# Conditioned block: normalised gated MLP, quantised down projection, per-batch adapter

A Trainium2 kernel in raw Bass, and a series of changes to it. Each change is traced through the code, then its result is given.

The kernel walks 4096 rows of `x` in eight chunks of 512, the first and last unrolled and the six between in a loop of three passes. For each chunk the sync engine loads `xn`, Activation squares it, Pool computes `rstd`, the rows are scaled, and the tensor engine transposes them into PSUM banks from which `xh` and `xl` are split. The up products, the gated activation, the quantised down product and the residual then form `x1`, while the weight deltas are summed on the side; a second phase runs the per-batch adapter layers from `x1`. Every engine has its own stream, and counting semaphores such as `x_in`, `x_squared`, `x_rstd`, `x_scaled`, `ta_full` and `ta_freed` order them. `xn` is a single buffer, so `load_x` waits on `ta_full` until the previous chunk has been transposed.

## The inputs

The reference program's inputs, by name, type and shape:

~~~text
x: float32 [4, 1024, 512]
cond_256: float32 [4, 128]
L0_cond_norm_w: float32 [512, 128]
L0_cond_up_w: float32 [4096, 512]
L0_cond_down_w: float32 [512, 2048]
L1_cond_Wd: float32 [128, 512]
L1_cond_bd: float32 [128]
L1_cond_Wu: float32 [512, 128]
L1_cond_bu: float32 [512]
L1_cond_Wdd: float32 [65536, 128]
L1_cond_bdd: float32 [65536]
L1_cond_Wdu: float32 [65536, 128]
L1_cond_bdu: float32 [65536]
~~~

## The kernel

This version passes the check below. Parts that the changes do not touch are left out, as marked.

~~~python
from contextlib import ExitStack
import concourse.bass as bass
from concourse import mybir
F32 = mybir.dt.float32
F16 = mybir.dt.float16
BF16 = mybir.dt.bfloat16
I32 = mybir.dt.int32
ALU = mybir.AluOpType
ACT = mybir.ActivationFunctionType
AX = mybir.AxisListType
RMAX = bass.bass_isa.ReduceOp.max
P = 128
ROUND = 1.5 * 2.0 ** 23
DELTA_SCALE = 0.1
EPS = 1e-6
COND_BITS = 14
X_BITS = 9
W_BITS = 14
def conditioned_block(nc, x, cond, norm_w, up_w, down_w, Wd, bd, Wu, bu, Wdd, bdd, Wdu, bdu, out):
    NB, L, D = x.shape
    C = cond.shape[1]
    FF = down_w.shape[1]
    BN = Wd.shape[0]
    N = NB * L
    CH = 512
    NCH = N // CH
    TT = CH // P
    KD = D // P
    FT = FF // P
    HB = C // 32
    HALF = CH // 2
    assert C == P and BN == P and D == CH and L == 2 * CH and NB == 4 and FT == 16 and TT == 4 and KD == 4
    xt = x.rearrange("b l d -> (b l) d")
    ot = out.rearrange("b l d -> (b l) d")
    x1_dram = nc.dram_tensor("x1_scratch", (N, D), F32, kind="Internal").ap()
    def rows(ap, c):
        return ap[bass.ds(c * CH, CH), :].rearrange("(t p) d -> p t d", p=P)
    with ExitStack() as ctx:
        def sb(name, shape, dt):
            return ctx.enter_context(nc.sbuf_tensor(name, shape, dt))
        def sem(name):
            return ctx.enter_context(nc.semaphore(name))
# ... lines 43 to 55 left out
        xl = x_halves[:, :, 1]
        xn = sb("xn", [P, TT, D], F32)
        xr = sb("xr", [P, 2, D], F32)
        g = sb("g", [P, 2, CH], F32)
# ... lines 60 to 65 left out
        dsum = sb("dsum", [P, 16, 16], F32)
        identf = sb("identf", [P, P], F32)
        identb = sb("identb", [P, P], BF16)
        ones = sb("ones", [P, P], F32)
# ... lines 70 to 99 left out
        bank = [ctx.enter_context(nc.psum_tensor(f"bank{i}", [P, 512], F32)) for i in range(8)]
        GATE, VAL = [bank[0], bank[1]], [bank[2], bank[3]]
        Y, HY, TA, TB = bank[4:8]
        def upn(jj, i):
            o = (jj % 3) * 1024 + i * 512
            return qreg[:, o:o + 512]
        def piece(p):
            o = 3072 + (p % 2) * 512
            return qreg[:, o:o + 512]
        def piece_q(p):
            return s_bc[:, :].bitcast(BF16)[:, (p % 2) * 512:(p % 2 + 1) * 512]
        def down_rows(dt):
            o = (4, 8, 12, 8)[dt]
            return h[:, o:o + 4, :].rearrange("p a b -> p (a b)")
        base = [s_bc[:, :], xr[:, 0, :], piece(0), piece(1)]
        def w_bank(jj):
            return (GATE[1], VAL[1]) if jj == 1 else (Y, TB)
        def x_bank(c, k):
            return (TA, GATE[0], VAL[0], HY)[k] if isinstance(c, int) and c < 0 else TA
        x1_buf = [xn, x_split[:, 0, :].rearrange("p (t d) -> p t d", t=TT)]
        x1T = w_hi_reg[:, 0:2 * KD * CH].rearrange("p (a k t) -> p a k t", a=2, k=KD)
        out_buf = w_hi_reg[:, 2 * KD * CH:].rearrange("p (a t d) -> p a t d", a=2, t=TT)
        down_T = w_lo_reg[:, 0:2 * CH].rearrange("p (a t) -> p a t", a=2)
        wd_now = nat_r[:, :, :, :].rearrange("p k a m -> p (k a m)")[:, 0:KD * BN].rearrange(
            "p (k n) -> p k n", k=KD)
        bu_bc = nat[:, 0, 0, :]
        x1_bank = [GATE[0], VAL[0], GATE[1], VAL[1]]
        up_bank = [HY, TB, Y, TB]
        last_bank = [TA, Y]
        cond_rep = xr[0:NB, 0, :]
        def leading(ap):
            return ap.bitcast(BF16)[:, 1::2]
        ident_ready, consts_ready = sem("ident_ready"), sem("consts_ready")
        small_in, base_in, cond_in = sem("small_in"), sem("base_in"), sem("cond_in")
        setup_pe, setup_act, setup_dve, setup_pool = (sem(n) for n in ("setup_pe", "setup_act", "setup_dve", "setup_pool"))
        desc_done, cond_spread, cond_turned, cond_copied, cond_ready, sc_copied = (sem(n) for n in ("desc_done", "cond_spread", "cond_turned", "cond_copied", "cond_ready", "sc_copied"))
        upn_in = [sem(f"upn_in{i}") for i in range(3)]
        w_squared, w_expd, w_scaled, w_turned = sem("w_squared"), sem("w_expd"), sem("w_scaled"), sem("w_turned")
        w_hi_done, w_lo_done = sem("w_hi_done"), sem("w_lo_done")
        rows_in, rows_summed = sem("rows_in"), sem("rows_summed")
        piece_in = [sem(f"piece_in{i}") for i in range(2)]
        piece_biased, piece_quant, mean_step, cond_abs_done, base_done, gelu_loaded = (sem(n) for n in (
            "piece_biased", "piece_quant", "mean_step", "cond_abs_done", "base_done", "gelu_loaded"))
        x_in, x_squared, ms_done, x_rstd, x_scaled = sem("x_in"), sem("x_squared"), sem("ms_done"), sem("x_rstd"), sem("x_scaled")
        ta_full, ta_freed, x_hi_done = sem("ta_full"), sem("ta_freed"), sem("x_hi_done")
        gate_full, val_full, gelu_done, h_done, abs_done, max_done = (sem(n) for n in (
            "gate_full", "val_full", "gelu_done", "h_done", "abs_done", "max_done"))
        absrun_turned, max_read, scale_step, s_turned, s_bc_done = (sem(n) for n in (
            "absrun_turned", "max_read", "scale_step", "s_turned", "s_bc_done"))
        h_scaled, q_done = sem("h_scaled"), sem("q_done")
        nat_in = [sem(f"nat_in{i}") for i in range(2)]
        nat_turned, nat_split, nat_split_rest, delta_mm, delta_sum, delta_read, delta_out = (sem(n) for n in (
            "nat_turned", "nat_split", "nat_split_rest", "delta_mm", "delta_sum", "delta_read", "delta_out"))
        xr_in = [sem(f"xr_in{i}") for i in range(2)]
        x1_out = [sem(f"x1_out{i}") for i in range(2)]
        y_full, y_done = sem("y_full"), sem("y_done")
        bu_in, bd_in = sem("bu_in"), sem("bd_in")
        x1_in = [sem(f"x1_in{i}") for i in range(2)]
        x1_turned, x1T_done = sem("x1_turned"), sem("x1T_done")
        round_added, q_done_act = sem("round_added"), sem("q_done_act")
        wd_copied, x1_biased, down_full, relu_done, up_full, up_done = (sem(n) for n in (
            "wd_copied", "x1_biased", "down_full", "relu_done", "up_full", "up_done"))
        out_done = [sem(f"out_done{i}") for i in range(2)]
        TA_BASE = KD
        TA_MEAN = TA_BASE + 2 + KD - 1
        TA_PIECE = TA_MEAN + 2
        TA0 = TA_PIECE + FT // 2
        def squares_in(c, j):
            return [t for t, a in enumerate((0, 0, 1, 1) if is_first(c) else (2, 3, 4, 5)) if a == j]
        def scalings_in(c, j):
            return [t for t, a in enumerate((2, 2, 3, 3) if is_first(c) else (7, 7, 8, 8)) if a == j]
        def turn_in(c, j):
            k = j - (4 if is_first(c) else 10)
            return [k] if 0 <= k < KD else []
        def mean_slot(c):
            return 1 if is_first(c) else 5
        def is_first(c):
            return isinstance(c, int) and c == 0
        def ta_x(c, k):
            if isinstance(c, int) and c < 0:
                return k
            if is_first(c):
                return TA_BASE + 2 + k + (k == KD - 1)
            return TA0 + KD * (c - 1) + k
        block = ctx.enter_context(nc.Block())
        def chunks(eng, run):
            run(0, 0, 0)
            with eng.Fori(0, NCH // 2 - 1) as i:
                run(2 * i + 1, 1, i + 1)
                run(2 * i + 2, 0, i + 1)
            run(NCH - 1, 1, None)
        @block.sync
        def _(sp):
            def load_x(c):
                if not is_first(c):
                    sp.wait_ge(ta_full, ta_x(c - 2, KD - 1) + 1)
                sp.dma_start(xn[:, :, :], rows(xt, c)).then_inc(x_in, 16)
            def load_up(jj):
                if jj >= 3:
                    sp.wait_ge(w_turned, 2 * (jj - 2))
                for i in range(2):
                    r = (jj + FT * i) * P
                    sp.dma_start(upn(jj, i), up_w[r:r + P, :]).then_inc(upn_in[jj % 3], 16)
            def load_rows(dt):
                if dt == 3:
                    sp.wait_ge(rows_summed, 4)
                sp.dma_start(down_rows(dt), down_w[dt * P:(dt + 1) * P, :]).then_inc(rows_in, 16)
            def load_pieces(i):
                for p in (2 * i, 2 * i + 1):
                    if i == 0 and p == 0:
                        sp.wait_ge(ta_full, TA_BASE + 2)
                    if i > 0:
                        sp.wait_ge(piece_quant, 4 * (i - 1) + 3 + p % 2)
                    dt, fb = p // 4, p % 4
                    sp.dma_start(piece(p), down_w[dt * P:(dt + 1) * P, fb * 512:(fb + 1) * 512]).then_inc(piece_in[p % 2], 16)
            def load_nat(c, j, stored=None):
                i = j // 2
                if j % 2 == 0:
                    src = Wdd[bass.ds((4 * c + i // 2) * 4 * D, 4 * D), :].rearrange(
                        "(q k r e) h -> k q r (e h)", q=4, k=KD, e=4)
                    for kk in range(2):
                        if kk == 1 and stored is not None:
                            sp.wait_ge(*stored)
                        sp.dma_start(nat[:, 0, kk, :], src[2 * (i % 2) + kk]).then_inc(nat_in[0], 16)
                else:
                    src = Wdu[bass.ds((FT * c + 2 * i) * 4 * BN, 2 * 4 * BN), :].rearrange(
                        "(a p e) h -> p a (e h)", a=2, e=4)
                    sp.dma_start(nat[:, 1, :, :], src).then_inc(nat_in[1], 16)
            def load_xr(c, t):
                if t >= 2:
                    sp.wait_ge(x1_out[t % 2], 16 * (2 * c + 1))
                sp.dma_start(xr[:, t % 2, :], xt[bass.ds(c * CH + t * P, P), :]).then_inc(xr_in[t % 2], 16)
            def store_x1(c, t):
                sp.wait_ge(y_done, TT * c + t + 1)
                sp.dma_start(x1_dram[bass.ds(c * CH + t * P, P), :], xr[:, t % 2, :]).then_inc(x1_out[t % 2], 16)
            def load_x1(c, par):
                sp.dma_start(x1_buf[par][:, :, :], rows(x1_dram, c)).then_inc(x1_in[par], 16)
            def load_next_x1(c, par):
                sp.wait_ge(x1_biased, TT * (c + 1))
                load_x1(c + 2, par)
            def store_out(c, par):
                sp.wait_ge(up_done, TT * (c + 1))
                sp.dma_start(rows(ot, c), out_buf[:, par, :, :]).then_inc(out_done[par], 16)
            def run(c, par, b):
                first, last = is_first(c), b is None
                for j in range(FT):
                    if first and j < FT - 4:
                        load_up(j + 4)
                    if not last and not first and j == 1:
                        load_x(c + 1)
                    if last and j == 4:
                        sp.wait_ge(ta_full, ta_x(c - 1, KD - 1) + 1)
                        load_x1(0, 0)
                        sp.wait_ge(val_full, FT * c)
                        load_x1(1, 1)
                    if not (last and j >= FT - 3):
                        sp.wait_ge(nat_turned, FT * c + j + 2)
                        if j < FT - 3:
                            load_nat(c, j + 3)
                        else:
                            stored = {FT - 3: (x1_out[0], 32 * c), FT - 1: (x1_out[1], 32 * c)}.get(j)
                            load_nat(c + 1, j + 3 - FT, None if first else stored)
                    if first and j == 4:
                        load_rows(3)
                        load_pieces(0)
                    if first and 7 <= j < 14:
                        load_pieces(j - 6)
                    if not first:
                        if j in (7, 8):
                            load_xr(c - 1, j - 7)
                        if 10 <= j < 10 + TT:
                            store_x1(c - 1, j - 10)
                        if j in (11, 12):
                            load_xr(c - 1, j - 9)
            sp.dma_start(cond_rows[:, :], cond).then_inc(cond_in, 16)
            sp.dma_start(g[:, 0, :].rearrange("p (k c) -> p k c", k=KD),
                         norm_w.rearrange("(k p) c -> p k c", p=P)).then_inc(small_in, 16)
            load_x(0)
            load_up(0)
            load_up(1)
            load_nat(0, 0)
            load_up(2)
            load_nat(0, 1)
            load_rows(0)
            sp.dma_start(base[0], Wd).then_inc(base_in, 16)
            sp.wait_ge(cond_turned, 1)
            sp.dma_start(base[1], bdd.rearrange("(n d) -> n d", d=D)).then_inc(base_in, 16)
            sp.dma_start(base[2].rearrange("p (k n) -> p k n", k=KD),
                         Wu.rearrange("(k p) n -> p k n", p=P)).then_inc(base_in, 16)
            sp.dma_start(base[3].rearrange("p (k n) -> p k n", k=KD),
                         bdu.rearrange("(k p n) -> p k n", p=P, n=BN)).then_inc(base_in, 16)
            with nc.allow_non_contiguous_dma(reason="128 words, once"):
                sp.dma_start(bdc[:, :], bd.rearrange("(n a) -> n a", a=1)).then_inc(bd_in, 16)
            load_rows(1)
            load_rows(2)
            load_up(3)
            sp.wait_ge(nat_turned, 1)
            load_nat(0, 2)
            load_x(1)
            chunks(sp, run)
            c = NCH - 1
            for t in range(2):
                sp.wait_ge(x1_out[t], 32 * c)
                load_xr(c, t)
            sp.wait_ge(nat_turned, FT * NCH - 1)
            sp.dma_start(bu_bc, bu.rearrange("(a d) -> a d", a=1).to_broadcast([P, D])).then_inc(bu_in, 16)
            for par in range(2):
                load_next_x1(par, par)
            for par in range(2):
                store_out(par, par)
            for t in range(TT):
                store_x1(c, t)
# ... lines 312 to 326 left out
        def _(pool):
            pool.memset(identf[:, :], 0.0).then_inc(ident_ready, 1)
            pool.memset(identb[:, :], 0.0).then_inc(ident_ready, 1)
            pool.wait_ge(ident_ready, 2)
            for m in (identf, identb):
                pool.affine_select(out=m[:, :], in_=m[:, :], compare_op=ALU.not_equal, fill=1.0, base=0,
                                   pattern=[[-1, P]], channel_multiplier=1).then_inc(ident_ready, 1)
            pool.memset(ones[:, :], 1.0).then_inc(consts_ready, 1)
            pool.memset(mhalf[:, :], -0.5).then_inc(consts_ready, 1)
            pool.memset(cond_diag[:, :, :, :, :], 0.0).then_inc(consts_ready, 1)
            pool.wait_ge(consts_ready, 3)
            def norm_x(n):
                pool.wait_ge(ms_done, n + 1)
                pool.tensor_tensor(rstd[:, :], ss[:, :], mhalf[:, :], ALU.pow).then_inc(x_rstd, 1)
            def split_nat(c, j):
                ty, n = j % 2, FT * c + j
                pool.wait_ge(nat_turned, n + 1)
                if not (is_first(c) and j == 0):
                    pool.wait_ge(delta_mm, n)
                t, r = (x.rearrange("p k a m -> p (k a m)") for x in (natT[:, ty, :, :, :], nat_r))
                pool.tensor_tensor(r, t, leading(t), ALU.subtract).then_inc(nat_split, 1)
                pool.wait_ge(nat_split, 2 * n + 1)
                r, b3 = (x[:, 0, :, :].rearrange("p a m -> p (a m)") for x in (nat_r, nat_b3))
                pool.tensor_tensor(b3, r, leading(r), ALU.subtract).then_inc(nat_split, 1)
                if is_first(c):
                    r, b3 = (x[:, 1, :, :].rearrange("p a m -> p (a m)") for x in (nat_r, nat_b3))
                    pool.tensor_tensor(b3, r, leading(r), ALU.subtract).then_inc(nat_split_rest, 1)
            def run(c, par, b):
                first, last = is_first(c), b is None
                for j in range(FT):
                    if j == mean_slot(c) + 1 and not last:
                        norm_x(c + 1)
                    if j < FT - 1:
                        split_nat(c, j + 1)
                    elif not last:
                        split_nat(c + 1, 0)
            pool.wait_ge(setup_dve, 3)
            pool.wait_ge(cond_abs_done, 2)
            pool.partition_all_reduce(allmax[:, :], absmax[:, :], P, RMAX).then_inc(setup_pool, 1)
            norm_x(0)
            split_nat(0, 0)
            chunks(pool, run)
            pool.wait_ge(delta_out, 4 * NCH)
            pool.wait_ge(bu_in, 16)
            def batch(b):
                if not is_first(b):
                    pool.wait_ge(down_full, 2 * b)
                pool.tensor_copy(wd_now,
                                 wd_all[:, :, bass.ds(b, 1), :].rearrange("p k b n -> p k (b n)")).then_inc(wd_copied, 1)
                for par in range(2):
                    c = 2 * b + par
                    pool.wait_ge(x1_turned, KD * (c + 1))
                    if not is_first(b):
                        pool.wait_ge(out_done[par], 16 * b)
                    for t in range(TT):
                        pool.tensor_tensor(out_buf[:, par, t, :], x1_buf[par][:, t, :], bu_bc,
                                           ALU.add).then_inc(x1_biased, 1)
            batch(0)
            with pool.Fori(1, NB) as b:
                batch(b)
        @block.scalar
        def _(act):
            def square_x(n, par, t):
                if t == 0:
                    act.wait_ge(x_in, 16 * (n + 1))
                    if not is_first(n):
                        act.wait_ge(x_rstd, n)
                act.activation(xl[:, par, t, :].bitcast(BF16), xn[:, t, :], ACT.Square, accum_out=ss[:, t:t + 1]).then_inc(x_squared, 1)
            def scale_x(n, t):
                if t == 0:
                    act.wait_ge(x_rstd, n + 1)
                act.activation(xn[:, t, :], xn[:, t, :], ACT.Copy, scale=rstd[:, t:t + 1]).then_inc(x_scaled, 1)
            def x_hi(c, par, k):
                if k == 0:
                    act.wait_ge(sc_copied, c + 2)
                act.wait_ge(ta_full, ta_x(c, k) + 1)
                act.activation(xh[:, par, k, :], x_bank(c, k)[:, :], ACT.Copy, scale=sc_now[:, k:k + 1]).then_inc(x_hi_done, 1)
            def w_square(jj):
                act.wait_ge(upn_in[jj % 3], 32 * (jj // 3 + 1))
                for i in range(2):
                    m = 2 * jj + i
                    if m > 0:
                        act.wait_ge(w_squared, m)
                    act.activation(xr[:, 1, :], upn(jj, i), ACT.Square, accum_out=wss[:, m:m + 1]).then_inc(w_squared, 1)
            def w_hi_half(jj):
                for i in range(2):
                    m, ft = 2 * jj + i, jj + FT * i
                    act.wait_ge(w_turned, m + 1)
                    act.activation(w_hi[:, :, ft * P:(ft + 1) * P],
                                   w_bank(jj)[i][:, :].rearrange("p (k f) -> p k f", k=KD), ACT.Copy).then_inc(w_hi_done, 1)
            def copy_pieces(i):
                dt, f0 = i // 2, 8 * (i % 2)
                act.wait_ge(ta_full, TA_PIECE + i + 1)
                act.activation(wqT[:, f0:f0 + 8, dt * P:(dt + 1) * P],
                               TA[:, :].bitcast(BF16).rearrange("p (f d) -> p f d", f=8), ACT.Copy).then_inc(ta_freed, 1)
            def copy_scales(c):
                act.wait_ge(s_turned, c + 1)
                act.activation(s_bc[:, :], TB[:, :], ACT.Copy).then_inc(s_bc_done, 1)
            def run(c, par, b):
                first, last = is_first(c), b is None
                for j in range(FT):
                    n = FT * c + j
# ... lines 429 to 463 left out
            act.wait_ge(ident_ready, 3)
            act.activation(dummy[:, :], identf[:, 0:1], ACT.Gelu).then_inc(gelu_loaded, 1)
            act.wait_ge(setup_pe, 1)
            act.activation(g[:, 1, :], GATE[0][:, :], ACT.Copy).then_inc(setup_act, 1)
# ... lines 468 to 477 left out
            def copy_x1(c, par, slices=range(KD)):
                if not (isinstance(c, int) and c < 2) and 0 in slices:
                    act.wait_ge(down_full, c - 1)
                for k in slices:
                    act.wait_ge(x1_turned, KD * c + k + 1)
                    act.activation(x1T[:, par, k, :], x1_bank[k][:, :], ACT.Copy).then_inc(x1T_done, 1)
            def relu_down(c, par):
                act.wait_ge(down_full, c + 1)
                if not (isinstance(c, int) and c < 2):
                    act.wait_ge(up_full, TT * (c - 1))
                act.activation(down_T[:, par, :], TA[:, :], ACT.Relu, bias=bdc[:, 0:1]).then_inc(relu_done, 1)
            def round_tiles(m0, m1):
                for m in range(m0, m1):
                    k = 2 * m + 1
                    act.wait_ge(h_scaled, FT * (NCH - 1) + k + 1)
                    act.activation(h[:, k, :], h[:, k, :], ACT.Copy, bias=ROUND).then_inc(round_added, 1)
                    act.wait_ge(round_added, m + 1)
                    act.activation(q[:, k, :], h[:, k, :], ACT.Copy, bias=-ROUND).then_inc(q_done_act, 1)
# ... lines 496 to 506 left out
            def batch(b):
                relu_down(2 * b, 0)
                copy_x1(2 * b + 1, 1)
                relu_down(2 * b + 1, 1)
                copy_x1(2 * b + 2, 0)
# ... lines 512 to 517 left out
        def _(dve):
# ... lines 519 to 534 left out
            def w_scale(jj):
                for i in range(2):
                    m = 2 * jj + i
                    dve.tensor_scalar(upn(jj, i), upn(jj, i), winv[:, m:m + 1], None, ALU.mult).then_inc(w_scaled, 1)
            def w_lo_half(jj):
                for i in range(2):
                    m, ft = 2 * jj + i, jj + FT * i
                    cols = slice(ft * P, (ft + 1) * P)
                    dve.wait_ge(w_hi_done, m + 1)
                    dve.tensor_tensor(w_lo[:, :, cols], w_bank(jj)[i][:, :].rearrange("p (k f) -> p k f", k=KD),
                                      w_hi[:, :, cols], ALU.subtract).then_inc(w_lo_done, 1)
            def mean_square(n):
                dve.wait_ge(x_squared, TT * (n + 1))
                dve.tensor_scalar(ss[:, :], ss[:, :], 1.0 / D, EPS, ALU.mult, ALU.add).then_inc(ms_done, 1)
            def scales_of_batch(c, b):
                dve.tensor_copy(sc_now[:, :], sc[:, :, bass.ds(b, 1)].rearrange("p k b -> p (k b)")).then_inc(sc_copied, 1)
            def x_lo(c, par, k):
                n = c + 1
                if k == 0:
                    dve.wait_ge(sc_copied, n + 1)
                dve.wait_ge(x_hi_done, KD * n + k + 1)
                dve.scalar_tensor_tensor(xl[:, par, k, :], x_bank(c, k)[:, :], sc_now[:, k:k + 1], xh[:, par, k, :],
                                         ALU.mult, ALU.subtract).then_inc(ta_freed, 1)
            def finish_max(c):
                dve.wait_ge(absrun_turned, c + 1)
                dve.tensor_reduce(m4[:, :], TB[:, :].rearrange("p (t f) -> p t f", t=TT), AX.X, ALU.max).then_inc(max_read, 1)
                dve.wait_ge(max_read, c + 1)
                dve.tensor_scalar(mc[:, :], m4[:, :], 1e-5, None, ALU.max).then_inc(scale_step, 1)
                dve.wait_ge(scale_step, 4 * c + 1)
                dve.reciprocal(rs[:, :], mc[:, :]).then_inc(scale_step, 1)
                dve.wait_ge(scale_step, 4 * c + 2)
                dve.tensor_scalar(s4[:, :], rs[:, :], 127.0, None, ALU.mult).then_inc(scale_step, 1)
                dve.tensor_scalar(fy[:, :], mc[:, :], wtot[:, 3:4], None, ALU.mult).then_inc(scale_step, 1)
            def quantise(c, k0):
                if k0 == 0:
                    dve.wait_ge(s_bc_done, c + 1)
                for k in (k0, k0 + 1):
                    dve.tensor_tensor(h[:, k, :], h[:, k, :], s_bc[:, :], ALU.mult).then_inc(h_scaled, 1)
                for k in (k0, k0 + 1):
                    dve.wait_ge(h_scaled, FT * c + k + 1)
                    dve.tensor_scalar(q[:, k, :], h[:, k, :], ROUND, ROUND, ALU.add, ALU.subtract).then_inc(q_done, 1)
            def quant_pieces(i):
                for p in (2 * i, 2 * i + 1):
                    dve.wait_ge(piece_biased, p + 1)
                    dve.tensor_scalar(piece(p), piece(p), ROUND + 1.0, ROUND - 1.0, ALU.min, ALU.max).then_inc(piece_quant, 1)
                if i > 0:
                    dve.wait_ge(ta_full, TA_PIECE + i)
                for p in (2 * i, 2 * i + 1):
                    dve.wait_ge(piece_quant, 4 * i + 1 + p % 2)
                    dve.tensor_scalar(piece_q(p), piece(p), ROUND, None, ALU.subtract).then_inc(piece_quant, 1)
            def turn_nat(c, j):
                ty, n = j % 2, FT * c + j
                dve.wait_ge(nat_in[ty], (16, 32)[1 - ty] * (FT // 2 * c + j // 2 + 1))
                if not (is_first(c) and j < 2):
                    dve.wait_ge(delta_mm, n - 1)
                for kk in range(2):
                    last = dve.transpose(natT[:, ty, kk, :, :].rearrange("p a (r e) -> p e a r", e=4), nat[:, ty, kk, :])
                last.then_inc(nat_turned, 1)
            def split_rest(c, j):
                n = FT * c + j
                dve.wait_ge(nat_split, 2 * n + 1)
                r, b3 = (x[:, 1, :, :].rearrange("p a m -> p (a m)") for x in (nat_r, nat_b3))
                dve.tensor_tensor(b3, r, leading(r), ALU.subtract).then_inc(nat_split_rest, 1)
            def add_deltas(c, half):
                e = 2 * c + half
                sums = HY[:, :].rearrange("p (g v w) -> p g v w", v=2, w=16)
                dve.wait_ge(delta_mm, FT // 2 * (e + 1))
                if not (is_first(c) and half == 0):
                    dve.wait_ge(delta_out, 2 * e)
                dve.tensor_scalar(dsum[:, :, :], sums[:, :, 0, :], delta_unit[:, 0:1], None, ALU.mult).then_inc(delta_sum, 1)
# ... lines 605 to 614 left out
            def residual(c, t, bank=Y):
                dve.wait_ge(y_full, TT * c + t + 1)
                dve.wait_ge(xr_in[t % 2], 16 * (2 * c + t // 2 + 1))
                dve.wait_ge(scale_step, 4 * c + 4)
                dve.scalar_tensor_tensor(xr[:, t % 2, :], bank[:, :], fy[:, t:t + 1], xr[:, t % 2, :],
                                         ALU.mult, ALU.add).then_inc(y_done, 1)
            def turn_next_nat(c, j, last):
                if j < FT - 1:
                    turn_nat(c, j + 1)
                elif not last:
                    turn_nat(c + 1, 0)
            def run(c, par, b):
                first, last = is_first(c), b is None
                for j in range(FT):
                    n = FT * c + j
# ... lines 630 to 640 left out
                    if first and j == 2:
                        dve.wait_ge(ta_full, TA_BASE + 1)
                        dve.tensor_copy(wd_all[:, :, 0, :], TA[:, :].rearrange("p (k n) -> p k n", k=KD)).then_inc(ta_freed, 1)
                    if first and j == 3:
                        dve.wait_ge(ta_full, TA_BASE + 2)
                        dve.tensor_copy(wu_all[:, 0, :], TA[:, :]).then_inc(ta_freed, 1)
                    if first and j == 7:
                        dve.wait_ge(ta_full, TA_MEAN + 1)
                        dve.tensor_scalar(wtot[:, 1:2], TA[:, 0:1], 1.0 / (D * FF), 1e-5, ALU.mult,
                                          ALU.max).then_inc(ta_freed, 1)
# ... lines 651 to 732 left out
            dve.tensor_scalar(sc[:, :, :], sc[:, :, :], inv2[:, 0:1], 2.0 ** X_BITS, ALU.mult, ALU.mult).then_inc(setup_dve, 1)
            dve.wait_ge(x_rstd, 1)
            for t in range(TT):
                dve.tensor_scalar(xn[:, t, :], xn[:, t, :], rstd[:, t:t + 1], None, ALU.mult).then_inc(x_scaled, 1)
            w_exponents(0)
            w_scale(0)
# ... lines 739 to 763 left out
            def add_up(c, par, tiles=range(TT)):
                for t in tiles:
                    dve.wait_ge(up_full, TT * c + t + 1)
                    dve.wait_ge(x1_biased, TT * c + t + 1)
                    o = out_buf[:, par, t, :]
                    dve.tensor_tensor(o, up_bank[t][:, :], o, ALU.add).then_inc(up_done, 1)
            def quantise_last(k0):
                c = NCH - 1
                for k in (k0, k0 + 1):
                    dve.tensor_tensor(h[:, k, :], h[:, k, :], s_bc[:, :], ALU.mult).then_inc(h_scaled, 1)
                dve.wait_ge(h_scaled, FT * c + k0 + 1)
                dve.tensor_scalar(q[:, k0, :], h[:, k0, :], ROUND, ROUND, ALU.add, ALU.subtract).then_inc(q_done, 1)
# ... lines 776 to 794 left out
        def _(pe):
            def turn_w(jj):
                for i in range(2):
                    m = 2 * jj + i
                    pe.wait_ge(w_scaled, m + 1)
                    if jj == 1:
                        pe.wait_ge(setup_dve, 1)
                    if jj == 2:
                        pe.wait_ge(w_lo_done, i + 1)
                    if jj > 2:
                        pe.wait_ge(w_lo_done, m - 1)
                    for k in range(KD):
                        mm = pe.transpose(w_bank(jj)[i][:, k * P:(k + 1) * P], upn(jj, i)[:, k * P:(k + 1) * P], identf[:, :])
                    mm.then_inc(w_turned, 1)
            def turn_x(c, k):
                n, u = c + 1, ta_x(c, k)
                if k == 0:
                    pe.wait_ge(x_scaled, TT * (n + 1))
                if not (isinstance(u, int) and u < KD):
                    pe.wait_ge(ta_freed, u)
                for t in range(TT):
                    mm = pe.transpose(x_bank(c, k)[:, t * P:(t + 1) * P], xn[:, t, k * P:(k + 1) * P], identf[:, :])
                mm.then_inc(ta_full, 1)
            def turn_pieces(i):
                pe.wait_ge(piece_quant, 4 * i + 4)
                pe.wait_ge(ta_freed, TA_PIECE + i)
                for p in (2 * i, 2 * i + 1):
                    for a in range(4):
                        o = (4 * (p % 2) + a) * P
                        mm = pe.transpose(TA[:, :].bitcast(BF16)[:, o:o + P], piece_q(p)[:, a * P:(a + 1) * P], identb[:, :])
                mm.then_inc(ta_full, 1)
            def up_products(par, ft, bank, done):
                cols = slice(ft * P, (ft + 1) * P)
                for k in range(KD):
                    pe.matmul(bank[:, :], w_hi[:, k, cols], xh[:, par, k, :], start=(k == 0), stop=False)
                    pe.matmul(bank[:, :], w_hi[:, k, cols], xl[:, par, k, :], start=False, stop=False)
                    mm = pe.matmul(bank[:, :], w_lo[:, k, cols], xh[:, par, k, :], start=False, stop=(k == KD - 1))
                mm.then_inc(done, 1)
            def delta_products(c, j):
                ty, i = j % 2, j // 2
                pe.wait_ge(nat_split, 2 * (FT * c + j) + 2)
                pe.wait_ge(nat_split_rest, FT * c + j + 1)
                if j == 8:
                    pe.wait_ge(delta_read, 2 * c + 1)
                if j == 0 and not is_first(c):
                    pe.wait_ge(delta_read, 2 * c)
                i %= FT // 4
                for kk in range(2):
# ... lines 843 to 846 left out
                    for a in range(HB):
                        for v, w in enumerate(parts):
                            mm = pe.matmul(HY[:, o:o + 32], w[:, a * P:(a + 1) * P],
                                           cond_diag[:, a, :, :, :].rearrange("p v q b -> p (v q b)"),
                                           start=(a == 0 and v == 0), stop=(a == HB - 1 and v == 2))
                mm.then_inc(delta_mm, 1)
            def turn_absrun(c):
                pe.wait_ge(max_done, FT * (c + 1))
                for t in range(TT):
                    mm = pe.transpose(TB[:, t * P:(t + 1) * P], absrun[:, t * P:(t + 1) * P], identf[:, :])
                mm.then_inc(absrun_turned, 1)
            def spread_scales(c):
                pe.wait_ge(scale_step, 4 * c + 3)
                for t in range(TT):
                    mm = pe.transpose(TB[:, t * P:(t + 1) * P], s4[:, t:t + 1].to_broadcast([P, P]), identf[:, :])
                mm.then_inc(s_turned, 1)
            def down_products(c, t, banks=(Y,)):
                if t == 0:
                    pe.wait_ge(ta_freed, TA0)
                if len(banks) == 1:
                    pe.wait_ge(q_done, FT * (c + 1))
                elif t == 0:
                    pe.wait_ge(q_done, FT * c + FT // 2)
                if t >= len(banks):
                    pe.wait_ge(y_done, TT * c + t + 1 - len(banks))
                bank = banks[t % len(banks)]
                for f in range(FT):
                    mm = pe.matmul(bank[:, :], q[:, f, t * P:(t + 1) * P], wqT[:, f, :], start=(f == 0), stop=(f == FT - 1))
                mm.then_inc(y_full, 1)
            def run(c, par, b):
                first, last = is_first(c), b is None
                if first:
                    pe.wait_ge(ta_freed, KD)
                else:
                    pe.wait_ge(h_done, FT * c - 1)
                for j in range(FT):
# ... lines 883 to 895 left out
                    if first and j in (2, 3):
# ... lines 897 to 899 left out
                        for k in range(KD):
                            mm = pe.transpose(TA[:, k * P:(k + 1) * P], base[2 * (j - 2)][:, k * P:(k + 1) * P], identf[:, :])
                        mm.then_inc(ta_full, 1)
                    if not first and j == 0:
                        turn_absrun(c - 1)
                    if first and j == 0:
                        turn_w(1)
                    if first and j + 2 < FT:
                        turn_w(j + 2)
                    if first and j == 7:
                        pe.wait_ge(mean_step, 1)
                        pe.wait_ge(ta_freed, TA_MEAN)
                        pe.matmul(TA[:, 0:1], ones[:, :], wtot[:, 0:1], start=True, stop=True).then_inc(ta_full, 1)
                    if not (first and j < 2):
                        pe.wait_ge(h_done, n - 1)
                    up_products(par, j, VAL[j % 2], val_full)
                    if not first and j == 0:
                        spread_scales(c - 1)
                    if not last:
                        for k in turn_in(c, j):
                            turn_x(c, k)
                    if first and j >= 8:
                        turn_pieces(j - 8)
                    if not first and 9 <= j < 9 + TT:
                        down_products(c - 1, j - 9)
            pe.wait_ge(ident_ready, 4)
            pe.wait_ge(cond_in, 16)
            pe.wait_ge(cond_spread, 1)
            pe.transpose(VAL[0][:, 0:NB], cond_rows[:, :], identf[0:NB, 0:NB])
            for a in range(HB):
                mm = pe.transpose(VAL[0][:, NB * (a + 1):NB * (a + 2)], cond_rep[:, a * P:(a + 1) * P], identf[0:NB, 0:NB])
            mm.then_inc(cond_turned, 1)
            pe.wait_ge(small_in, 16)
            for k in range(KD):
                mm = pe.transpose(GATE[0][:, k * P:(k + 1) * P], g[:, 0, k * P:(k + 1) * P], identf[:, :])
            mm.then_inc(setup_pe, 1)
            pe.wait_ge(setup_act, 1)
            pe.wait_ge(cond_copied, 2)
            for k in range(KD):
                mm = pe.matmul(GATE[1][:, k * NB:(k + 1) * NB], g[:, 1, k * P:(k + 1) * P], condT[:, :], start=True, stop=True)
            mm.then_inc(setup_pe, 1)
            for k in range(KD):
                turn_x(-1, k)
            turn_w(0)
            chunks(pe, run)
            def turn_x1(c, b, par, slices=range(KD)):
                if 0 in slices:
                    pe.wait_ge(x1_in[par], 16 * (b + 1))
                for k in slices:
                    if not is_first(c):
                        pe.wait_ge(x1T_done, KD * (c - 1) + k + 1)
                    else:
                        pe.wait_ge((gelu_done, h_done)[k % 2], FT * NCH - 1 + k // 2)
                    for t in range(TT):
                        mm = pe.transpose(x1_bank[k][:, t * P:(t + 1) * P], x1_buf[par][:, t, k * P:(k + 1) * P], identf[:, :])
                    mm.then_inc(x1_turned, 1)
            def down_layer(c, b, par):
                pe.wait_ge(wd_copied, b + 1)
                pe.wait_ge(x1T_done, KD * (c + 1))
                if not is_first(c):
                    pe.wait_ge(relu_done, c)
                for k in range(KD):
                    mm = pe.matmul(TA[:, :], wd_now[:, k, :], x1T[:, par, k, :], start=(k == 0), stop=(k == KD - 1))
                mm.then_inc(down_full, 1)
            def up_layer(c, b, par):
                pe.wait_ge(relu_done, c + 1)
                for t in range(TT):
                    if t == 0 and not is_first(c):
                        pe.wait_ge(up_done, TT * (c - 1) + 1)
                    if t == 1 and not is_first(c):
                        pe.wait_ge(up_done, TT * c)
                    if t == 2 and not (isinstance(c, int) and c < 2):
                        pe.wait_ge(y_done, TT * NCH)
                    if t == 3:
                        pe.wait_ge(up_done, TT * c + 2)
                    pe.matmul(up_bank[t][:, :], down_T[:, par, t * P:(t + 1) * P],
                              wu_all[:, bass.ds(b, 1), :].rearrange("p b d -> p (b d)"),
# ... lines 977 to 997 left out
            def batch(b):
                c = 2 * b
                down_layer(c, b, 0)
                turn_x1(c + 1, b, 1)
                up_layer(c, b, 0)
                down_layer(c + 1, b, 1)
                turn_x1(c + 2, b + 1, 0)
                up_layer(c + 1, b, 1)
# ... lines 1006 to 1013 left out
INPUTS = ["x", "cond_256", "L0_cond_norm_w", "L0_cond_up_w", "L0_cond_down_w", "L1_cond_Wd", "L1_cond_bd", "L1_cond_Wu",
          "L1_cond_bu", "L1_cond_Wdd", "L1_cond_bdd", "L1_cond_Wdu", "L1_cond_bdu"]
def kernel(**inputs):
# ... lines 1017 to 1021 left out
    for name in INPUTS:
        a = np.ascontiguousarray(inputs[name])
        arrays[f"in_{name}"] = a
        args.append(nc.dram_tensor(f"in_{name}", a.shape, mybir.dt.from_np(a.dtype), kind="ExternalInput").ap())
    out = nc.dram_tensor("out_y", arrays["in_x"].shape, F32, kind="ExternalOutput").ap()
# ... lines 1027 to 1030 left out
~~~

## The check

Each version is built for the chip and then run in the instruction-level simulator with its race detector on. The run must end, and the outputs must be finite and agree with the reference within bounds. A version can fail by a data race (a PSUM bank conflict among them), a semaphore race, a deadlock, NaN or inf, wrong values, a read of memory that it has not written, or a refusal by the build. The simulator fills memory that was never written with NaN and refuses most reads of bytes that still belong to an earlier tile.

## Change 1, to the kernel above

~~~diff
--- before.py
+++ after.py
@@ -191,8 +191,7 @@
         @block.sync
         def _(sp):
             def load_x(c):
-                if not is_first(c):
-                    sp.wait_ge(ta_full, ta_x(c - 2, KD - 1) + 1)
+                sp.wait_ge(ta_full, ta_x(c - 2, KD - 1) + 1)
                 sp.dma_start(xn[:, :, :], rows(xt, c)).then_inc(x_in, 16)
             def load_up(jj):
                 if jj >= 3:
@@ -274,7 +273,8 @@
             sp.dma_start(cond_rows[:, :], cond).then_inc(cond_in, 16)
             sp.dma_start(g[:, 0, :].rearrange("p (k c) -> p k c", k=KD),
                          norm_w.rearrange("(k p) c -> p k c", p=P)).then_inc(small_in, 16)
-            load_x(0)
+            for t in range(TT):
+                sp.dma_start(xn[:, t, :], xt[t * P:(t + 1) * P, :]).then_inc(x_in, 16)
             load_up(0)
             load_up(1)
             load_nat(0, 0)
@@ -387,10 +387,11 @@
         @block.scalar
         def _(act):
             def square_x(n, par, t):
-                if t == 0:
-                    act.wait_ge(x_in, 16 * (n + 1))
-                    if not is_first(n):
-                        act.wait_ge(x_rstd, n)
+                if is_first(n):
+                    act.wait_ge(x_in, 16 * (t + 1))
+                elif t == 0:
+                    act.wait_ge(x_in, 16 * (n + TT))
+                    act.wait_ge(x_rstd, n)
                 act.activation(xl[:, par, t, :].bitcast(BF16), xn[:, t, :], ACT.Square, accum_out=ss[:, t:t + 1]).then_inc(x_squared, 1)
             def scale_x(n, t):
                 if t == 0:
@@ -938,8 +939,12 @@
             for k in range(KD):
                 mm = pe.matmul(GATE[1][:, k * NB:(k + 1) * NB], g[:, 1, k * P:(k + 1) * P], condT[:, :], start=True, stop=True)
             mm.then_inc(setup_pe, 1)
-            for k in range(KD):
-                turn_x(-1, k)
+            for t in range(TT):
+                pe.wait_ge(x_scaled, t + 1)
+                for k in range(KD):
+                    mm = pe.transpose(x_bank(-1, k)[:, t * P:(t + 1) * P], xn[:, t, k * P:(k + 1) * P], identf[:, :])
+                    if t == TT - 1:
+                        mm.then_inc(ta_full, 1)
             turn_w(0)
             chunks(pe, run)
             def turn_x1(c, b, par, slices=range(KD)):
~~~

The change loads chunk 0 of `x` as four row-tile DMAs on `x_in`, moves the waits in `square_x` to match, drops the guard in `load_x`, and makes the tensor engine transpose chunk 0 tile by tile. Two things are to be checked: whether each `ta_full` increment follows the last transpose into its bank, and whether `x_in` at `16 * (t + 1)` implies that tile `t` of `xn` has landed.

The new loop puts 16 transposes on the tensor queue, `t` outermost. Only at `t == TT - 1` does a transpose carry `mm.then_inc(ta_full, 1)`, and for each `k` it is the fourth into its bank. Matmuls complete in program order, so `ta_full` at `k + 1` follows all four transposes into `x_bank(-1, k)`. The total is 4, as with `turn_x`. This place holds.

The four row-tile DMAs each add 16 to `x_in`, and no wait separates them, so all four can be in flight together. Each spans 128 partitions and runs on 16 DMA engines, each adding 1 when its own share has landed. The Trainium skill, page "DMA: Bandwidth & Descriptors", states that early engine completions of a later DMA can fill the count of an earlier one on a shared semaphore. Let the eight engines of partitions 0 to 63 finish tiles 0 and 1 first: `x_in` reads 8 + 8 = 16 while partitions 64 to 127 of tile 0 are still moving. `act.wait_ge(x_in, 16 * (t + 1))` passes for `t` 0, and the Square reads bytes of `xn[:, 0, :]` that have not landed.

Verdict: it fails with a semaphore race.

Result: the version failed with a semaphore race.

~~~text
SemaphoreRace: Activation (I-1574) waits for semaphore $134 x_in >= 16, which can be met by SP (I-54) (incremented it to 16) and also by SP (I-57) (incremented it to 64): on hardware the wait may pass after either.
~~~

## Change 2, to the kernel above

~~~diff
--- before.py
+++ after.py
@@ -140,6 +140,7 @@
         piece_in = [sem(f"piece_in{i}") for i in range(2)]
         piece_biased, piece_quant, mean_step, cond_abs_done, base_done, gelu_loaded = (sem(n) for n in (
             "piece_biased", "piece_quant", "mean_step", "cond_abs_done", "base_done", "gelu_loaded"))
+        x0_in = [sem(f"x0_in{t}") for t in range(TT)]
         x_in, x_squared, ms_done, x_rstd, x_scaled = sem("x_in"), sem("x_squared"), sem("ms_done"), sem("x_rstd"), sem("x_scaled")
         ta_full, ta_freed, x_hi_done = sem("ta_full"), sem("ta_freed"), sem("x_hi_done")
         gate_full, val_full, gelu_done, h_done, abs_done, max_done = (sem(n) for n in (
@@ -191,8 +192,7 @@
         @block.sync
         def _(sp):
             def load_x(c):
-                if not is_first(c):
-                    sp.wait_ge(ta_full, ta_x(c - 2, KD - 1) + 1)
+                sp.wait_ge(ta_full, ta_x(c - 2, KD - 1) + 1)
                 sp.dma_start(xn[:, :, :], rows(xt, c)).then_inc(x_in, 16)
             def load_up(jj):
                 if jj >= 3:
@@ -274,7 +274,8 @@
             sp.dma_start(cond_rows[:, :], cond).then_inc(cond_in, 16)
             sp.dma_start(g[:, 0, :].rearrange("p (k c) -> p k c", k=KD),
                          norm_w.rearrange("(k p) c -> p k c", p=P)).then_inc(small_in, 16)
-            load_x(0)
+            for t in range(TT):
+                sp.dma_start(xn[:, t, :], xt[t * P:(t + 1) * P, :]).then_inc(x0_in[t], 16)
             load_up(0)
             load_up(1)
             load_nat(0, 0)
@@ -387,10 +388,11 @@
         @block.scalar
         def _(act):
             def square_x(n, par, t):
-                if t == 0:
-                    act.wait_ge(x_in, 16 * (n + 1))
-                    if not is_first(n):
-                        act.wait_ge(x_rstd, n)
+                if is_first(n):
+                    act.wait_ge(x0_in[t], 16)
+                elif t == 0:
+                    act.wait_ge(x_in, 16 * n)
+                    act.wait_ge(x_rstd, n)
                 act.activation(xl[:, par, t, :].bitcast(BF16), xn[:, t, :], ACT.Square, accum_out=ss[:, t:t + 1]).then_inc(x_squared, 1)
             def scale_x(n, t):
                 if t == 0:
~~~

The change loads chunk 0 of `x` as four row-tile DMAs, each on its own `x0_in` semaphore, and drops the first-chunk guard in `load_x`. Two things are to be checked: whether `x0_in[t]` at 16 implies that tile `t` of `xn` has landed, and whether `x_in` at `16 * n` implies that the load of chunk `n` is complete for every later chunk.

Each of the four DMAs fills `xn[:, t, :]` from rows `t * P` to `(t + 1) * P`, the rows that `rows(xt, 0)` maps to tile `t`, and adds 16 to its own `x0_in[t]`. One DMA feeds each semaphore, and its full 16 is reached only when every engine's share has landed. `act.wait_ge(x0_in[t], 16)` stands in front of the Square that reads that tile, so each tile is complete when read.

`load_x` is now called for chunks 1 to 7 only: `load_x(1)`, then `load_x(c + 1)` for `c` 1 to 6. Dropping the guard therefore adds no wait to any call; `load_x(1)` awaits `ta_x(-1, 3) + 1` = 4. The call for chunk `n` is the `n`th to add 16, which gives `16 * n`. The call for chunk `n + 1` waits until chunk `n` is transposed, and that lies behind `x_scaled`, `x_rstd`, `ms_done`, `x_squared` and the Squares that passed `x_in` at `16 * n`. One load is in flight at a time, so the count belongs to chunk `n` alone. Tiles 1 to 3 follow tile 0 on Activation's FIFO queue.

Verdict: it passes the check.

Result: the version passed the check.

## Change 3, to the kernel above

~~~diff
--- before.py
+++ after.py
@@ -938,8 +938,12 @@
             for k in range(KD):
                 mm = pe.matmul(GATE[1][:, k * NB:(k + 1) * NB], g[:, 1, k * P:(k + 1) * P], condT[:, :], start=True, stop=True)
             mm.then_inc(setup_pe, 1)
-            for k in range(KD):
-                turn_x(-1, k)
+            for t in range(TT):
+                pe.wait_ge(x_scaled, t + 1)
+                for k in range(KD):
+                    mm = pe.transpose(x_bank(-1, k)[:, t * P:(t + 1) * P], xn[:, t, k * P:(k + 1) * P], identf[:, :])
+                    if t == TT - 1:
+                        mm.then_inc(ta_full, 1)
             turn_w(0)
             chunks(pe, run)
             def turn_x1(c, b, par, slices=range(KD)):
~~~

The change makes the tensor engine transpose chunk 0 tile by tile, waiting on `x_scaled` once per tile, where it had gone bank by bank through `turn_x`. Two things are to be checked: whether `x_scaled` at `t + 1` implies that tile `t` of `xn` is scaled, and whether each `ta_full` increment implies that all four transposes into the bank its readers take are finished.

After `dve.wait_ge(x_rstd, 1)` the vector engine issues four `tensor_scalar` ops over `xn[:, t, :]`, in order of `t`, each adding 1 to `x_scaled` on completion; its queue is strict FIFO. A later chunk's `scale_x` needs `x_rstd` at 2 or more, hence `ms_done` at 2, `x_squared` at 8, `x_in` at 32 and so `load_x(1)`, which waits for `ta_full` at 4. While the new loop runs, the count comes from these four ops only, so `t + 1` means that tiles 0 to `t` are scaled. The op on tile `t + 1` touches other bytes than the transposes of tile `t`.

The loop issues 16 transposes; those of tile `t` write columns `t * P` to `(t + 1) * P` of `TA`, `GATE[0]`, `VAL[0]` and `HY`, so none overwrites another. Only the four at `t == TT - 1` increment `ta_full`. The Trainium skill, page "TensorE: Matmul & The Clock Gate", states that matmuls complete in program order, so count `k + 1` covers all four pieces of bank `k`. `x_hi` with `c` -1 waits for exactly `k + 1`, and the total stays `KD` = 4 for every later index.

Verdict: it passes the check.

Result: the version passed the check.

## Change 4, on top of change 3

~~~diff
--- before.py
+++ after.py
@@ -191,8 +191,7 @@
         @block.sync
         def _(sp):
             def load_x(c):
-                if not is_first(c):
-                    sp.wait_ge(ta_full, ta_x(c - 2, KD - 1) + 1)
+                sp.wait_ge(ta_full, ta_x(c - 2, KD - 1) + 1)
                 sp.dma_start(xn[:, :, :], rows(xt, c)).then_inc(x_in, 16)
             def load_up(jj):
                 if jj >= 3:
~~~

The change removes the `is_first` guard in `load_x`, so that every call, the one for chunk 0 included, waits on `ta_full` before its DMA. Two things are to be checked: whether `ta_full` can reach the value awaited in `load_x(0)` without that load's data, and whether `load_x(1)` overwrites `xn` only after all the tile-by-tile transposes of chunk 0 have read it.

`load_x(0)` now runs `sp.wait_ge(ta_full, ta_x(c - 2, KD - 1) + 1)` with `c - 2` = -2. `ta_x` returns `k` for a negative integer, so the awaited value is 3 + 1 = 4. The first four increments of `ta_full` are those of the tile loop at `t == TT - 1`, ahead of `chunks(pe, run)` on the tensor queue, and that pass waits for `x_scaled` at 4.

The four scalings stand behind `dve.wait_ge(x_rstd, 1)`; `norm_x(0)` needs `ms_done` at 1; `mean_square(0)` needs `x_squared` at 4; `square_x` with `n` 0 needs `x_in` at 16. The DMA that would bring `x_in` from 0 to 16 is the one behind the `ta_full` wait, and `load_x(1)` is further back on the same queue. The circle is closed: `x_in`, `x_squared`, `x_scaled` and `ta_full` all stay at 0.

`load_x(1)` awaits `ta_x(-1, 3) + 1` = 4, and the fourth increment sits on the last of the 16 transposes, which complete in order. All reads of chunk 0 would precede that overwrite, but the sync queue never gets there.

Verdict: it deadlocks.

Result: the version deadlocked.

~~~text
DeadlockException: Deadlock detected!
simulate(): machine quiescent with 68 timeline(s) still parked — deadlock:
  core 0 I-1572: parked on DeviceAcquire { device: Engine { engine: Activation, component: WAIT_STAGE }, role: OTHER, parts: DeviceParts { mask: 65535, mode: 0 } }
  core 0 I-1572: parked on SemWait { wait: SyncWait { sync_type: semaphore, id: 134, ant_name: Some("x_in"), wait_mode: sem_ge_imm, wait_value: Some(16), wait_reg: None }, receive_overhead_ns: 8 }
  core 0 I-1573: parked on DeviceAcquire { device: Engine { engine: Activation, component: WAIT_STAGE }, role: OTHER, parts: DeviceParts { mask: 65535, mode: 0 } }
  core 0 I-1574: parked on DeviceAcquire { device: Engine { engine: Activation, component: WAIT_STAGE }, role: OTHER, parts: DeviceParts { mask: 65535, mode: 0 } }
[cut]
~~~
